# A change to a kernel

A Trainium2 kernel in raw Bass. Each change is traced through the code before it is run; then its result is given, and at the end why.

## The inputs

From the reference program:

~~~python
kernel_name = 'mk_decoder_postln_d1_seqx_r8_ef5c97'
~~~

The reference program's inputs, by name, type and shape:

~~~text
x: float32 [32, 128, 128]
ctx_1024: float32 [32, 77, 128]
L0_attn_in_proj_w: float32 [772, 128]
L0_attn_conv_w: float32 [512, 1, 4]
L0_attn_conv_b: float32 [512]
L0_attn_norm_w: float32 [256]
L0_attn_out_proj_w: float32 [128, 256]
L0_attn_dt_bias: float32 [4]
L0_attn_A_log: float32 [4]
L0_attn_D_param: float32 [4]
L0_xattn_Wq: float32 [128, 128]
L0_xattn_bq: float32 [128]
L0_xattn_Wk: float32 [128, 128]
L0_xattn_bk: float32 [128]
L0_xattn_Wv: float32 [128, 128]
L0_xattn_bv: float32 [128]
L0_ffn_keys: float32 [16, 128]
L0_ffn_w1: float32 [16, 512, 128]
L0_ffn_b1: float32 [16, 512]
L0_ffn_w2: float32 [16, 128, 512]
L0_ffn_b2: float32 [16, 128]
L0_ffn_rw: float32 [16, 128]
L0_ffn_rb: float32 [16]
~~~

## The kernel

This version passes the check below. Parts that the changes do not touch are left out, as marked.

~~~python
from contextlib import ExitStack
import numpy as np
import concourse.bass as bass
from concourse import mybir
F32 = mybir.dt.float32
F32R = mybir.dt.float32r
F16 = mybir.dt.float16
BF16 = mybir.dt.bfloat16
I32 = mybir.dt.int32
U32 = mybir.dt.uint32
ALU = mybir.AluOpType
ACT = mybir.ActivationFunctionType
AX_X = mybir.AxisListType.X
PE, ACTE, SPE = mybir.EngineType.PE, mybir.EngineType.Activation, mybir.EngineType.SP
P = 128
SEQS, L, D = 32, 128, 128
TOKENS = SEQS * L
LC = 77
HEADS, HD = 4, 64
INNER = HEADS * HD
CONV = INNER + 2 * P
TAPS = 4
PLAIN, TAPPED = (0, 1), (2, 3)
E, TOPK, FF = 16, 4, 512
NF = FF // P
EPS = 1e-5
GT = 4
GROUPS = SEQS // GT
GTOK = GT * L
PADT = 132
OFF = TAPS - 1
STEP = 256
# ... lines 33 to 46 left out
ROWS_RING, WD_RING, Y_RING, HID_RING = 8, 28, 16, 3
BATCH = 4
BATCH_SEMS = Y_RING // BATCH
PART_BUFS, TOTALS = 4, 3
REGION = TOKENS + STEP
MULTIPLES = TOKENS // P
ROW_W = 130
W_COL, DST_COL = 128, 129
W_SCALE = 64.0
# ... lines 56 to 62 stand in the diff
WORDS = PLANNED // WORD
def decoder_layer(nc, x, xT, ctxT, in_wT, conv_w, conv_wc, conv_b, norm_w, out_wT, dt_bias, a_log, d_param,
                  wq, bq, wk, bk, wv, bv, keysT, w1T, b1T, w2T, b2, rwT, rb, out):
    with ExitStack() as ctx:
        def sb(name, shape, dt=F32):
            return ctx.enter_context(nc.sbuf_tensor(name, shape, dt))
        def bank(name):
            return ctx.enter_context(nc.psum_tensor(name, [P, 512], F32))
        sems = {}
        def sem(name):
            if name not in sems:
                sems[name] = ctx.enter_context(nc.semaphore(name))
            return sems[name]
        def wait(eng, name, count):
            if not (isinstance(count, int) and count <= 0):
                eng.wait_ge(sem(name), count)
        def wait_load(eng, name, g, p):
            if p is None:
                wait(eng, name, 16 * g + 16)
            else:
                wait(eng, name, 8 * (g - p) + 16)
# ... lines 84 to 86 left out
        ident = sb("ident", [P, P])
        ident16 = sb("ident16", [P, P], F16)
        causal = sb("causal", [P, P])
        after = sb("after", [P, P])
# ... lines 91 to 104 left out
        conv_hi = sb("conv_hi", [P, TAPS, CONV], F32R)
        conv_lo = sb("conv_lo", [P, TAPS, CONV], F32R)
        z_hi = sb("z_hi", [P, INNER], F32R)
        z_lo = sb("z_lo", [P, INNER], F32R)
        convb = sb("convb", [P, 4])
        convb_half = sb("convb_half", [P, 4])
        tap_w = sb("tap_w", [P, 4, TAPS])
        tap_half = sb("tap_half", [P, 4, TAPS])
        out_wn = sb("out_wn", [P, 2, D])
        normw = sb("normw", [P, 2])
        dcol = sb("dcol", [P, 2])
        d_diag = sb("d_diag", [P, 2, P])
        dtb = sb("dtb", [P, HEADS])
        alog = sb("alog", [P, HEADS])
        a_exp = sb("a_exp", [P, HEADS])
        wq_s = sb("wq_s", [P, D])
        wk_s = sb("wk_s", [P, D])
        wv_n = sb("wv_n", [P, D])
        bq_s = sb("bq_s", [P, 1])
        bk_s = sb("bk_s", [P, 1])
        bv_n = sb("bv_n", [P, D])
        keys_s = sb("keys_s", [P, E])
        rw_s = sb("rw_s", [P, E])
        rb_s = sb("rb_s", [P, E])
        keys_sq = sb("keys_sq", [P, E])
        route_w = sb("route_w", [P, E])
        route_b = sb("route_b", [P, E])
        w_all = sb("w_all", [P, E, 4 * FF], F16)
        def w_views(w):
            lead = "p e" if len(w.shape) == 3 else "p"
            cut = (lambda a, b: w[:, :, a:b]) if len(w.shape) == 3 else (lambda a, b: w[:, a:b])
            return (cut(0, FF).rearrange(f"{lead} (f m) -> {lead} f m", m=P),
                    cut(FF, 2 * FF).rearrange(f"{lead} (f m) -> {lead} f m", m=P),
                    cut(2 * FF, 4 * FF).rearrange(f"{lead} (f a m) -> {lead} f a m", a=2, m=D))
        w1_hi, w1_lo, w2_16 = w_views(w_all[:, :, :])
        b1_s = sb("b1_s", [P, E, NF])
        b2_16 = sb("b2_16", [P, E, D], F16)
        ARENA = 11430
        arena = sb("arena", [P, ARENA])
        used = {"at": 0}
        def take(*shape):
            n = int(np.prod(shape))
            v = arena[:, used["at"]:used["at"] + n]
            used["at"] += n
            assert used["at"] <= ARENA, used["at"]
            if len(shape) == 2:
                v = v.rearrange("p (a b) -> p a b", b=shape[1])
# ... lines 152 to 168 stand in the diff
        th = [take(GTOK) for _ in range(2)]
        xbc = take(4, GTOK)
        z_gate = take(GT, INNER)
        xdt = take(GT, INNER)
        cb_masked = take(GT, L)
        decay = [take(HEADS, L) for _ in range(2)]
        gatedT = take(GT, 2, P)
        res1 = take(GT, D)
        x1_at = used["at"]
        x1 = [take(GT, D) for _ in range(2)]
        junk = take(INNER)
        kT_s = take(GT, LC)
        used["at"] = 0
# ... lines 182 to 185 left out
        assert used["at"] <= x1_at
        used["at"] = x1_at
# ... lines 188 to 206 left out
        assert used["at"] <= x1_at + GT * D
        used["at"] = x1_at + GT * D
        done_pairs = take(LATER, E)[0:1, :, :]
        done_singles = take(SINGLES, E)[0:1, :, :]
        used["at"] = 0
# ... lines 212 to 214 left out
        x2_back = [w[:, :, :].bitcast(F32).rearrange("p j (h c) -> p (j h) c", c=GT * D) for w in (conv_hi, conv_lo)]
        dta = sb("dta", [P, 2, SEQS * HEADS])
        dta_g = [sb(f"dta_g{p}", [P, 2, GT * HEADS]) for p in range(2)]
        xT_g = [sb(f"xT_g{p}", [P, GT, L]) for p in range(2)]
        x_hi = [sb(f"x_hi{p}", [P, GT, PADT], F32R) for p in range(2)]
        x_lo = [sb(f"x_lo{p}", [P, GT, PADT], F32R) for p in range(2)]
        adt = [sb(f"adt{h}", [P, 2 * HEADS, L]) for h in range(2)]
# ... lines 222 to 225 left out
        probT = sb("probT", [P, GT, L])
# ... lines 227 to 230 left out
        b2_stage = rows[0][0:1, :, :, :].rearrange("p t k w -> p (t k w)")[:, 0:E * D]
        b2_lo = rows[1][0:1, :, :, :].rearrange("p t k w -> p (t k w)")[:, 0:E * D // 2].bitcast(F16)
        staged = [rows[n // 2][:, :, :, :].rearrange("p t k w -> p (t k w)")[:, n % 2 * 2 * FF:(n % 2 + 1) * 2 * FF].bitcast(F16)
                  for n in range(STAGED)]
        w_stage = [sb(f"w_stage{p}", [P, FF]) for p in range(2)]
        over = x1T_s[0:1, 0:E * MULTIPLES].rearrange("p (e m) -> p e m", m=MULTIPLES)
        before_e = qT_s[0:1, 0:E * E].rearrange("p (a b) -> p a b", b=E)
        xgT = [w[:, STEP * n:STEP * (n + 1)].bitcast(F16).rearrange("p (a b) -> p a b", a=2)
               for w in (*(xT[:, :, :].rearrange("p t l -> p (t l)") for xT in xT_g), *w_stage) for n in range(2)]
        assert len(xgT) == ROWS_RING
# ... lines 241 to 308 left out
        DVE_LAST = (
# ... lines 310 to 312 left out
            ("scaled", 0), ("hid_second", 1), ("hid_first", 2), ("scaled", 1), ("hid_second", 2), ("top", 7),
            ("hid_first", 3), ("scaled", 2), ("hid_second", 3), ("chosen", 7), ("hid_first", 4), ("scaled", 3),
# ... lines 315 to 320 left out
        def group_loop(eng, parts_of, order):
            def iteration(g, p):
                for part, lag in order:
                    if isinstance(g, int) and not 0 <= g - lag < GROUPS:
# ... lines 325 to 328 left out
            with eng.Fori(FIRST_LOOPED // 2, (GROUPS - 1) // 2) as i:
# ... lines 330 to 335 left out
        def read_plan(plan, at, n, engine, max_val):
            _, values = nc.values_load_multi_w_load_instructions(
                plan[0:1, bass.ds(at, n)], engines=(engine,), min_val=0, max_val=max_val,
# ... lines 339 to 364 left out
            u = UNIT_AT.index(j)
            n, k = UNITS[u]
            return sum(p for p, _ in UNITS[:u]), n, PAIRS + sum(q for _, q in UNITS[:u]), k
        def read_unit(j, engine):
            pair, n, single, k = unit_entries(j)
            return of_unit(j, read_experts(pair, n, engine), read_experts(single, k, engine) if k else [])
        def w_half(layer, e, hl):
# ... lines 372 to 382 stand in the diff
            at = read_plan(pad_at, first, E // 2, engine, E * REGION - STEP)
            for e in range(E // 2):
                eng.dma_start(rows_dram[bass.ds(at[e], P), :], pad_rows[:, 0, :]).then_inc(sem("padded"), 16)
        @block.sync
# ... lines 387 to 410 stand in the diff
            load(wq_s[:, :], wq)
            load(wk_s[:, :], wk)
# ... lines 413 to 425 stand in the diff
            def load_ctx(g, p):
                wait(sp, "v_proj", g - 1)
                wait(sp, "k_proj", g - 1)
                sp.dma_start(ctx_s[p][:, :, 0:LC],
                             ctxT[:, bass.ds(GT * g, GT), :]).then_inc(sem(f"ctx_loaded{p}"), 16)
            def load_w(wT, first):
                def run(c, p):
                    for n in range(2):
                        wait(sp, "w_low", 4 * c + first + n - 1)
                        load(w_stage[n][:, :], wT[:, bass.ds(2 * c + n, 1), :].rearrange("d e f -> d (e f)"),
# ... lines 436 to 438 left out
            sp.wait_ge(sem("b2_split"), 2)
            load(b2_16[1:2, :, :].rearrange("p e d -> p (e d)"), b2_lo, "b2_moved")
            group_loop(sp, {"load_x": load_x, "load_w1": load_w(w1T, 0), "load_w2": load_w(w2T, 2), "load_ctx": load_ctx}, LOADS)
            for p in range(2):
                sp.wait_ge(sem(f"rows_sent{p}"), 16 * GT * TOPK * len(range(p, EARLY_GROUPS, 2)) + 16)
            sp.wait_ge(sem("plan"), EARLY_PLANNED)
            def load_block(j, cols, at):
                r, n = j % ROWS_RING, len(range(STEP)[cols])
                halves = rows_dram[bass.ds(at, n), 0:D].bitcast(F16).rearrange("r (a d) -> r a d", a=2)
                sp.dma_start(xgT[r][:, :, cols], halves, transpose=True).then_inc(sem(f"xg_loaded{r}"), 16)
                sp.dma_start(row_wd[j % WD_RING][:, cols.start // P:cols.stop // P, :],
                             rows_dram[bass.ds(at, n), W_COL:ROW_W].rearrange("(i p) w -> p i w", p=P)
                             ).then_inc(sem(f"xg_loaded{r}"), 16)
            def load_unit(first):
# ... lines 453 to 456 left out
                for j in range(first, first + len(rows_at)):
                    if j == ROWS_RING // 2:
                        sp.wait_ge(sem("w_low"), 2 * E)
                    if j >= ROWS_RING:
                        sp.wait_ge(sem("up"), 2 * (j - ROWS_RING) + 2)
                    if j >= WD_RING:
                        sp.wait_ge(parts_sem(j - WD_RING), parts_landed(j - WD_RING))
                    width = STEP // len(rows_at[j - first])
                    for h, at in enumerate(rows_at[j - first]):
                        load_block(j, slice(h * width, (h + 1) * width), at)
                    m = j + 3
                    if m < STEPS and two_experts(m):
                        if mixed_no(m) >= STAGED // HALVES:
                            sp.wait_ge(sem("down"), m - sum(UNITS[-1]) + HALVES + 1)
                        for e, place in zip(ex[m - first], staged_at(m)):
                            sp.dma_start(place, w_all[:, bass.ds(e, 1), :].rearrange("p e w -> p (e w)")
# ... lines 473 to 475 left out
            pad_experts(sp, SPE, 0)
            pad_experts(sp, SPE, E // 2)
            load_unit(UNIT_AT[2])
            sp.wait_ge(sem("padded"), 16 * E)
            for p in range(2):
                sp.wait_ge(sem(f"rows_sent{p}"), 16 * GT * TOPK * GROUPS // 2 + 16)
            sp.wait_ge(sem("plan"), N_PLAN)
# ... lines 483 to 485 left out
            sp.wait_ge(sem("counts"), 2)
            for p in range(2):
                sp.wait_ge(sem(f"x2_stored{p}"), 16 * (GROUPS // 2))
            for n in range(2):
                sp.dma_start(x2_back[n], x2_dram[n * GROUPS // 2:(n + 1) * GROUPS // 2, :, :].rearrange("g p n -> p g n")
                             ).then_inc(sem("x2_loaded"), 16)
            for j in range(STEPS - BATCH * BATCH_SEMS, STEPS, BATCH):
                sp.wait_ge(parts_sem(j), parts_landed(j))
            for f in range(GROUPS):
                if f >= PART_BUFS:
                    sp.wait_ge(sem("sum"), 2 * (f - PART_BUFS + 1))
                sp.dma_start(parts[f % PART_BUFS].rearrange("p t k d -> p (t k d)"), parts_v[f, :, :]
                             ).then_inc(sem(f"parts_loaded{f % PART_BUFS}"), 16)
            for p in range(2):
                sp.wait_ge(sem(f"stored{p}"), 16 * (GROUPS // 2))
        @block.gpsimd
        def _(pool):
            pool.memset(ident[:, :], 0.0).then_inc(sem("const0"), 1)
# ... lines 504 to 510 left out
            pool.memset(b2_16[:, :, :], 0.0).then_inc(c, 1)
# ... lines 512 to 516 left out
            for p in range(2):
                pool.memset(x_hi[p][:, :, :].bitcast(F32), 0.0).then_inc(c, 1)
                pool.memset(x_lo[p][:, :, :].bitcast(F32), 0.0).then_inc(c, 1)
# ... lines 520 to 531 left out
            for m in (ident, ident16):
# ... lines 533 to 536 left out
            pool.affine_select(out=after_f, in_=ones[:, :], compare_op=ALU.is_gt, fill=0.0, base=0,
                               pattern=[[-1, P]], channel_multiplier=1).then_inc(c, 1)
            pool.affine_select(out=before_f, in_=ones[:, :], compare_op=ALU.is_gt, fill=0.0, base=0,
# ... lines 540 to 546 left out
            def spread_adt(g, p, h):
# ... lines 548 to 550 left out
                col = dta_g[p][:, 1, 2 * HEADS * h:2 * HEADS * (h + 1)]
                pool.affine_select(out=adt[h][:, :, :], in_=col.unsqueeze(2).to_broadcast([P, 2 * HEADS, L]),
                                   compare_op=ALU.is_ge, fill=0.0, base=0,
                                   pattern=[[0, 2 * HEADS], [1, L]], channel_multiplier=-1
                                   ).then_inc(sem("adt"), 1)
            def inv_sqrt(n, src, name_in, count, name_out, done_count):
                wait(pool, name_in, count)
                pool.tensor_tensor(var_e[n][:, :], src, eps4[:, :], ALU.add).then_inc(sem(name_out + "_e"), 1)
# ... lines 559 to 562 left out
            for p in range(2):
                half = slice(p * P // 2, (p + 1) * P // 2)
# ... lines 565 to 573 left out
            def send_rows(c_, p, t):
# ... lines 575 to 577 left out
                wait(pool, "dst", 2 * c_ + 1)
# ... lines 579 to 586 left out
            def send_parts(j):
                pool.wait_ge(sem("y_scaled"), j + 1)
                gate()
                for h in range(HALVES):
                    dst = row_wd[j % WD_RING][:, h, 1:2].bitcast(U32)
                    pool.indirect_dma_start(parts_dram, bass.IndirectOffsetOnAxis(ap=dst, axis=0),
                                            y_s[j % Y_RING][:, h, :], None, bounds_check=limit, oob_is_err=False
                                            ).then_inc(parts_sem(j), 16)
            pool_parts = ({"adt0": lambda g, p: spread_adt(g, p, 0),
                           "adt1": lambda g, p: spread_adt(g, p, 1), "norm_y": norm_y, "norm_a": norm_a,
                           "norm_b": norm_b} | {f"send{t}": rows_of(t) for t in range(GT)} | {"parts": lambda j, p: send_parts(j)})
            group_loop(pool, pool_parts, POOL_ORDER)
            last_parts(pool_parts, POOL_LAST)
            for j in range(sum(part == "parts" for part, _ in POOL_LAST), STEPS):
                send_parts(j)
            for f in range(GROUPS):
# ... lines 603 to 629 stand in the diff
                    act.activation(xbc[:, c, :], front[c % 2][:, :], ACT.Identity, bias=convb_half[:, c:c + 1])
                    wait(act, "bc", len(TAPPED) * (g - 1) + TAPPED.index(c + 2) + 1)
                    act.activation(th[c % 2], front[c % 2][:, :], ACT.Tanh, bias=convb_half[:, c:c + 1]
                                   ).then_inc(sem("conv_tanh"), 1)
# ... lines 634 to 641 stand in the diff
                                   scale=tap_half[:, c, TAPS - 1:TAPS]).then_inc(sem("first_tap"), 1)
                return run
            def tap_tanh(c):
                def run(g, p):
                    wait(act, f"taps{c}", (TAPS - 1) * (g + 1))
                    wait(act, "xbc", len(PLAIN) * g + PLAIN.index(c - 2) + 1)
                    act.activation(th[c % 2], xbc[:, c, :], ACT.Tanh).then_inc(sem("tap_tanh"), 1)
                return run
            def z_tanh(h):
                def run(g, p):
                    wait(act, "gatedT_ps", 2 * g)
                    wait(act, "sumsq", GT * g)
                    wait(act, "z_proj", 2 * g + h + 1)
# ... lines 655 to 658 left out
            def decays(t):
                def run(g, p):
                    wait(act, "seg", GT * g + t + 1)
                    wait(act, "y", GT * g + t - 1)
                    act.activation(decay[t % 2], segs[t % 2][:, :].rearrange("p (h l) -> p h l", h=HEADS),
                                   ACT.Exp).then_inc(sem("decay"), 1)
                return run
            def sum_squares(g, p):
                wait(act, "rms", g)
                for t in range(GT):
                    wait(act, "gated", 2 * g + t // 2 + 1)
                    wait(act, "sumsq", GT * g + t)
                    act.activation(junk, z_gate[:, t, :], ACT.Square, scale=INNER ** -0.5,
                                   accum_out=ss[:, t:t + 1]).then_inc(sem("sumsq"), 1)
            def gate_T(g, p):
                wait(act, "mixed", g)
                for h in range(2):
                    wait(act, "gatedT_ps", 2 * g + h + 1)
                    act.activation(gatedT[:, 2 * h:2 * h + 2, :, :],
                                   mids[1 - h][:, :].rearrange("p (t c l) -> p t c l", t=2, c=2), ACT.Copy
# ... lines 679 to 684 left out
            def x1_T(b, p):
                wait(act, "x1T_ps", b + 1)
                wait(act, "q_proj", b)
                act.activation(x1T_s[:, :], late[0][:, :], ACT.Copy).then_inc(sem("x1T"), 1)
# ... lines 689 to 692 left out
            def softmax(b, p):
# ... lines 694 to 696 left out
                for t in range(GT):
                    act.activation(prob[:, t, :], late[0][:, t * LC:(t + 1) * LC], ACT.Exp,
                                   bias=neg_max[:, t:t + 1], accum_out=prob_sum[:, t:t + 1]
                                   ).then_inc(sem("prob"), 1)
            def prob_T(b, p):
                wait(act, "probT_ps", b + 1)
                wait(act, "attended", b)
                act.activation(probT[0:LC, :, :], late[1][0:LC, :].rearrange("p (t l) -> p t l", t=GT),
                               ACT.Copy).then_inc(sem("probT"), 1)
            def x2_T(c, p):
                wait(act, "x2T_ps", c + 1)
                wait(act, "logits", c)
                act.activation(x2T_s[:, :], late[0][:, :], ACT.Copy).then_inc(sem("x2T"), 1)
            def row_high(c, p):
                wait(act, "x2", c + 1)
                act.wait_ge(sem(f"rows_sent{p}"), 8 * GT * TOPK * (c - p) + 16)
                act.activation(rows[p][:, :, 0, 0:D // 2].bitcast(F16), x2[p][:, :, :], ACT.Copy
# ... lines 714 to 723 left out
                wait(act, "x1T_ps", g - 1)
                wait(act, "res2", GT * (g - 1))
                normalise(0, g, res1, x1[p], "x1")
            def norm1(b, p):
                if not isinstance(b, int) or b >= 2:
                    act.wait_ge(sem(f"x2_stored{p}"), 8 * (b - p))
                wait(act, "x2T_ps", b - 1)
                wait(act, "row_low", b - 1)
# ... lines 732 to 737 stand in the diff
                            "p (f m) -> p f m", m=P), ACT.Copy, scale=W_SCALE).then_inc(sem("w_high"), 1)
                return run
            def top_exp(c, p):
                wait(act, "top_diff", c + 1)
                wait(act, "row_w", c)
                act.activation(e4[:, :, :], d4[:, :, :], ACT.Exp).then_inc(sem("top_exp"), 1)
                wait(act, "row_low", c + 1)
                act.activation(rows[p][:, :, 1:TOPK, 0:D],
                               rows[p][:, :, 0:1, 0:D].to_broadcast([P, GT, TOPK - 1, D]), ACT.Copy
                               ).then_inc(sem("row_copies"), 1)
            def gelus(j, ex):
                p = j % 2
                wait(act, "hid_low", 2 * (j - 1))
                for f in range(NF):
                    act.wait_ge(sem("up"), 2 * j + f // 2 + 1)
                    for n, e in enumerate(ex):
                        width = STEP // len(ex)
                        at = (f % 2) * STEP + n * width
                        ins = act.activation(hid[p][:, f, n * width:(n + 1) * width],
                                             banks[2 * p + f // 2][:, at:at + width], ACT.Gelu,
                                             bias=b1_s[:, bass.ds(e, 1), f:f + 1].rearrange("p e f -> p (e f)"),
                                             scale=1.0 / W_SCALE)
                    ins.then_inc(sem("hidden"), 1)
                    if f == 1:
                        wait(act, "down", j - HID_RING + 1)
                        act.wait_ge(sem("hidden"), NF * j + 2)
                        act.activation(hid16[j % HID_RING][:, 0:2, 0, :], hid[p][:, 0:2, :], ACT.Copy
# ... lines 765 to 774 left out
            act_parts = ({"split_x": split_x, "norm0": norm0, "norm1": norm1, "gate_T_out": gate_T, "x2_T_out": x2_T, "row_high": row_high,
# ... lines 776 to 778 left out
                       | {f"silu{c}": silu(c) for c in PLAIN} | {f"first_tap{c}": first_tap(c) for c in TAPPED}
                       | {f"tap_tanh{c}": tap_tanh(c) for c in TAPPED} | {f"z_tanh{h}": z_tanh(h) for h in range(2)}
# ... lines 781 to 785 left out
            def norm_out(f, p):
                act.wait_ge(sem("neg_mean"), f + 1)
                if not isinstance(f, int) or f >= 2:
# ... lines 789 to 794 left out
                act.dma_start(out[bass.ds(GT * f, GT), :, :].rearrange("s l d -> l s d"), y_out[p]
                              ).then_inc(sem(f"stored{p}"), 16)
            for f in range(GROUPS):
                norm_out(f, f % 2)
        @block.vector
        def _(dve):
            v = nc.vector
# ... lines 802 to 832 stand in the diff
            v.tensor_tensor(dt3[:, 0, :, :], dtv, dtb[:, :].unsqueeze(1).to_broadcast([P, SEQS, HEADS]), ALU.add
                            ).then_inc(sem("dt_done"), 1)
# ... lines 835 to 841 stand in the diff
            dve.wait_ge(sem("dt_done"), 4)
            v.scalar_tensor_tensor(dtw[:, 6, :], dtw[:, 5, :], 0.0, dtw[:, 2, :], ALU.is_equal, ALU.mult
                                   ).then_inc(sem("dt_done"), 1)
            v.tensor_scalar(dtw[:, 7, :], dtw[:, 5, :], 1e-30, None, ALU.max).then_inc(sem("dt_done"), 1)
            dve.wait_ge(sem("dt_done"), 6)
            v.reciprocal(dtw[:, 5, :], dtw[:, 7, :]).then_inc(sem("dt_done"), 1)
            dve.wait_ge(sem("dt_done"), 7)
            v.tensor_tensor(dtw[:, 7, :], dtw[:, 5, :], dtw[:, 2, :], ALU.mult).then_inc(sem("dt_done"), 1)
            dve.wait_ge(sem("dt_done"), 8)
            dve.wait_ge(sem("dt_act"), 3)
            v.tensor_tensor(dtw[:, 5, :], dtw[:, 7, :], dtw[:, 4, :], ALU.mult).then_inc(sem("dt_done"), 1)
            dve.wait_ge(sem("dt_done"), 9)
            v.tensor_tensor(dtw[:, 7, :], dtw[:, 5, :], dtw[:, 6, :], ALU.add).then_inc(sem("dt_done"), 1)
            dve.wait_ge(sem("dt_done"), 10)
# ... lines 856 to 878 stand in the diff
            def silu(c):
                def run(g, p):
                    wait(dve, "conv_tanh", len(PLAIN) * g + PLAIN.index(c) + 1)
                    v.scalar_tensor_tensor(xbc[:, c, :], th[c % 2], 1.0, xbc[:, c, :], ALU.add, ALU.mult
                                           ).then_inc(sem("xbc"), 1)
                return run
            def taps(c):
                def run(g, p):
                    wait(dve, "first_tap", len(TAPPED) * g + TAPPED.index(c) + 1)
                    out_all = xbc[:, c, :].rearrange("p (t l) -> p t l", t=GT)
                    raw = segs[c % 2][:, :].rearrange("p (t l) -> p t l", t=GT)
                    for n, j in enumerate(range(TAPS - 2, -1, -1)):
                        late_by = TAPS - 1 - j
                        wait(dve, f"taps{c}", (TAPS - 1) * g + n)
                        v.scalar_tensor_tensor(out_all[:, :, late_by:L], raw[:, :, 0:L - late_by],
                                               tap_half[:, c, j:j + 1], out_all[:, :, late_by:L], ALU.mult, ALU.add
                                               ).then_inc(sem(f"taps{c}"), 1)
                return run
            def tapped_silu(c):
                def run(g, p):
                    wait(dve, "tap_tanh", len(TAPPED) * g + TAPPED.index(c) + 1)
# ... lines 900 to 909 left out
            def times_dt(g, p):
                if isinstance(g, int) and g == 0:
                    dve.wait_ge(sem("keys_norm"), 1)
                    v.tensor_tensor(route_b[:, :], rb_s[:, :], late[1][:, 0:E], ALU.subtract
# ... lines 914 to 916 left out
                for h in range(2):
                    wait(dve, "x_turned", 2 * g + h + 1)
                    dtc = dta_g[p][:, 0, 2 * HEADS * h:2 * HEADS * (h + 1)]
                    v.tensor_tensor(xdt[:, 2 * h:2 * h + 2, :].rearrange("p t (h n) -> p (t h) n", n=HD),
                                    front[h][:, :].rearrange("p (a n) -> p a n", n=HD),
                                    dtc.unsqueeze(2).to_broadcast([P, 2 * HEADS, HD]), ALU.mult
                                    ).then_inc(sem("xdt"), 1)
            def mask_cb(g, p):
                wait(dve, "cb", g + 1)
                v.tensor_tensor(cb_masked, mids[0][:, :].rearrange("p (t l) -> p t l", t=GT),
                                causal[:, :].unsqueeze(1).to_broadcast([P, GT, L]), ALU.mult
                                ).then_inc(sem("cb_masked"), 1)
            def mix(t):
                def run(g, p):
                    wait(dve, "cb_masked", g + 1)
                    wait(dve, "decay", GT * g + t + 1)
                    v.tensor_tensor(decay[t % 2], decay[t % 2],
                                    cb_masked[:, t:t + 1, :].to_broadcast([P, HEADS, L]), ALU.mult
# ... lines 935 to 1002 left out
            def top_experts(c, p):
# ... lines 1004 to 1021 left out
                v.tensor_tensor(d4[:, :, :], top8[:, :, 0:TOPK], top8[:, :, 0:1].to_broadcast([P, GT, TOPK]),
                                ALU.subtract).then_inc(sem("top_diff"), 1)
            def chosen(c, p):
                wait(dve, "idx8", c + 1)
                v.tensor_copy(idx_f[:, :, :], idx8[:, :, 0:TOPK]).then_inc(sem("choice"), 1)
                wait(dve, "dst", 2 * c)
                v.tensor_scalar(rows[p][:, :, :, DST_COL].bitcast(U32),
                                dst_of[p][:, :].rearrange("p (t k) -> p t k", k=TOPK), 0.0, None, ALU.add
                                ).then_inc(sem("dst"), 1)
                v.tensor_scalar(dst_of[1 - p][:, :], dst_of[p][:, :], float(GTOK * TOPK), None, ALU.add
                                ).then_inc(sem("dst"), 1)
# ... lines 1033 to 1043 left out
            def weights(c, p):
# ... lines 1045 to 1180 left out
            def scaled(j):
# ... lines 1182 to 1185 left out
                v.tensor_tensor(y_s[q], banks[4 + j % 2][:, 0:HALVES * D].rearrange("p (i d) -> p i d", i=HALVES),
                                row_wd[r][:, :, 0:1].to_broadcast([P, HALVES, D]), ALU.mult
                                ).then_inc(sem("y_scaled"), 1)
            dve_parts = ({"early_plan": early_plan, "dt": group_dt, "x_low": x_low, "xdt": times_dt, "cb_masked": mask_cb, "res1": residual1,
                             "shift0": shift_of(0), "shift1": shift_of(1), "v_out": v_out, "neg_max": row_max, "res2": residual2,
                             "w1_low": w_low(0), "w2_low": w_low(2), "top": top_experts, "chosen": chosen,
                             "weight": weights, "slots": slots, "positions": positions}
                       | {f"xbc{c}": silu(c) for c in PLAIN} | {f"taps{c}": taps(c) for c in TAPPED}
                       | {f"bc{c}": tapped_silu(c) for c in TAPPED} | {f"z_gate{h}": z_gates(h) for h in range(2)}
                       | {f"mix{t}": mix(t) for t in range(GT)} | {f"gate{h}": gates(h) for h in range(2)} | {"hid_first": lambda j, p: hid_first(j), "hid_second": lambda j, p: hid_second(j),
                          "scaled": lambda j, p: scaled(j)})
# ... lines 1197 to 1199 left out
            for j in range(begun, STEPS + 1):
                if j < STEPS:
                    hid_first(j)
                scaled(j - 1)
# ... lines 1204 to 1229 left out
            def neg_means(f, p):
                dve.wait_ge(sem("mv2"), f + 1)
                dve.wait_ge(sem("rstd2"), f + 1)
                if not isinstance(f, int) or f >= 2:
# ... lines 1234 to 1236 left out
            def summed(f, p):
                sum_parts(f, p)
                if not isinstance(f, int) or f >= 1:
# ... lines 1240 to 1245 left out
        def _(pe):
            mm = nc.tensor.matmul
            def three(ps, lhi, llo, rhi, rlo, start=True, stop=True):
                mm(ps, lhi, rlo, start=start, stop=False)
                mm(ps, llo, rhi, start=False, stop=False)
                return mm(ps, lhi, rhi, start=False, stop=stop)
            pe.wait_ge(sem("xT_loaded"), 64)
            pe.wait_ge(sem("in_w_loaded"), 16)
            for n in range(SEQS):
# ... lines 1255 to 1261 stand in the diff
                        wait(pe, "x_hi", g + 1)
                        wait(pe, "x_lo", g + 1)
                    wait(pe, "xdt", 2 * (g - 1) + c % 2 + 1)
                    ps = front[c % 2][:, :]
                    w = slice(c * P, (c + 1) * P)
                    for j in range(TAPS):
                        ins = three(ps, conv_hi[:, j, w], conv_lo[:, j, w], x_hi[p][:, :, j:j + L],
                                    x_lo[p][:, :, j:j + L], start=(j == 0), stop=(j == TAPS - 1))
                    ins.then_inc(sem("conv"), 1)
                return run
            def project(c):
                def run(g, p):
                    wait(pe, "x_hi", g + 1)
                    wait(pe, "x_lo", g + 1)
                    wait(pe, "decay", GT * g - 1 + c % 2)
                    w = slice(c * P, (c + 1) * P)
                    three(segs[c % 2][:, :], conv_hi[:, TAPS - 1, w], conv_lo[:, TAPS - 1, w],
                          x_hi[p][:, :, OFF:OFF + L], x_lo[p][:, :, OFF:OFF + L]).then_inc(sem("proj"), 1)
                return run
            def z_proj(h):
                def run(g, p):
                    wait(pe, "conv_tanh", len(PLAIN) * g + h + 1)
                    for t in (2 * h, 2 * h + 1):
                        ins = three(front[h][:, (t % 2) * INNER:(t % 2 + 1) * INNER],
                                    x_hi[p][:, t, OFF:OFF + L], x_lo[p][:, t, OFF:OFF + L],
                                    z_hi[:, :], z_lo[:, :])
                    ins.then_inc(sem("z_proj"), 1)
                return run
            def turn_x(g, p):
# ... lines 1291 to 1297 stand in the diff
                    for t in (2 * h, 2 * h + 1):
                        for c in range(2):
                            at = (t % 2) * INNER + c * P
                            ins = nc.tensor.transpose(front[h][:, at:at + P], xbc[:, c, t * L:(t + 1) * L],
                                                      ident[:, :])
                    ins.then_inc(sem("x_turned"), 1)
            def segments(t):
                def run(g, p):
                    wait(pe, "adt", 2 * g + t // 2 + 1)
                    wait(pe, "decay", GT * g + t - 1)
                    if t < 2:
                        wait(pe, f"taps{TAPPED[t]}", (TAPS - 1) * (g + 1))
                    hs = slice(HEADS * (t % 2), HEADS * (t % 2 + 1))
                    mm(segs[t % 2][:, :], after[:, :], adt[t // 2][:, hs, :], start=True, stop=True).then_inc(sem("seg"), 1)
                return run
            def pair_products(g, p):
                wait(pe, "bc", len(TAPPED) * (g + 1))
                wait(pe, "gatedT", 2 * g)
                for t in range(GT):
                    ts = slice(t * L, (t + 1) * L)
                    ins = mm(mids[0][:, ts], xbc[:, 2, ts], xbc[:, 3, ts], start=True, stop=True)
                ins.then_inc(sem("cb"), 1)
            def outputs(t):
                def run(g, p):
# ... lines 1322 to 1328 left out
                    for c in range(2):
                        at = (t % 2) * INNER + c * P
                        mm(ps[:, at:at + P], xbc[:, c, t * L:(t + 1) * L], d_diag[:, c, :], start=True, stop=False)
                        for h in (2 * c, 2 * c + 1):
                            at = (t % 2) * INNER + h * HD
                            ins = mm(ps[:, at:at + HD], decay[t % 2][:, h, :], xdt[:, t, h * HD:(h + 1) * HD],
# ... lines 1335 to 1337 left out
            def gate_T(h):
                def run(g, p):
                    wait(pe, "gated", 2 * g + h + 1)
                    for t in (2 * h, 2 * h + 1):
                        for c in range(2):
                            at = (t % 2) * INNER + c * P
                            ins = nc.tensor.transpose(mids[1 - h][:, at:at + P], z_gate[:, t, c * P:(c + 1) * P],
                                                      ident[:, :])
                    ins.then_inc(sem("gatedT_ps"), 1)
                return run
            def mixed(g, p):
                wait(pe, "gatedT", 2 * g + 2)
                for t in range(GT):
                    for c in range(2):
                        ins = mm(mids[1][:, t * D:(t + 1) * D], gatedT[:, t, c, :], out_wn[:, c, :],
# ... lines 1353 to 1360 left out
            def v_proj(b, p):
                wait(pe, "x2T", b)
                for t in range(GT):
                    ins = mm(late[0][0:LC, t * D:(t + 1) * D], ctx_s[p][:, t, 0:LC], wv_n[:, :],
# ... lines 1365 to 1436 left out
            def up(j, ex):
# ... lines 1438 to 1443 left out
                for f in range(NF):
                    wait(pe, "hidden", NF * (j - 2) + 2 * (f // 2) + 2)
                    for h in range(len(ex)):
                        wh, wl, _ = weights_of(j, ex, h)
                        at = (f % 2) * STEP + h * width
# ... lines 1449 to 1505 left out
def kernel(x, ctx_1024, L0_attn_in_proj_w, L0_attn_conv_w, L0_attn_conv_b, L0_attn_norm_w, L0_attn_out_proj_w,
# ... lines 1507 to 1515 left out
    (xx, cc, inw, cw, cb, nw, ow, dtb, al, dp, wq, bq, wk, bk, wv, bv, keys, w1, b1, w2, b2, rw, rb) = a
    laid = dict(
        x=xx, xT=xx.reshape(TOKENS, D).T, ctxT=cc.transpose(2, 0, 1), in_wT=inw.T,
        conv_w=cw.reshape(CONV, TAPS).T.reshape(-1), conv_wc=cw.reshape(4, P, TAPS).transpose(1, 0, 2), conv_b=cb.reshape(4, P).T, norm_w=nw.reshape(2, P).T,
        out_wT=ow.T.reshape(2, P, D).transpose(1, 0, 2), dt_bias=dtb, a_log=al, d_param=dp,
# ... lines 1521 to 1533 left out
~~~

## The check

Each version is built for the chip and then run in the instruction-level simulator with its race detector on. The run must end, and the outputs must be finite and agree with the reference within bounds. A version can fail by a data race, a semaphore race, a deadlock, NaN or inf, wrong values, a read of memory that it has not written, or a refusal by the build. The simulator fills memory that was never written with NaN and refuses most reads of bytes that still belong to an earlier tile.

## Change 1, to the kernel above

~~~diff
--- before.py
+++ after.py
@@ -56,7 +56,9 @@
 SKIP_DST = 1 << 20
 NORM_FACT = float(1.0 / np.sqrt(np.float32(D)))
 N_CONST = 26
-N_WEIGHTS = 20
+FIRST_STAGED = 6
+N_WEIGHTS = 18
+PLAIN_W = len(PLAIN) * P
 N_SCALED = 9
 EARLY_PLANNED, PADS_PLANNED, N_PLAN = 18, 21, 57
 WORD = 4
@@ -152,17 +154,25 @@
             if len(shape) == 3:
                 v = v.rearrange("p (a b c) -> p a b c", b=shape[1], c=shape[2])
             return v
-        in_w = take(CONV + INNER + HEADS)
-        conv_wb = take(TAPS, CONV)
-        conv_f = take(TAPS, CONV)
-        z_half = take(INNER)
-        xT_all = take(SEQS, L)
-        dtw = take(8, SEQS * HEADS)
-        after_f = take(P)
-        before_f = take(P)
-        out_w = take(2, D)
-        wv_s = take(D)
-        bv_s = take(D)
+        in_order = w_all[:, FIRST_STAGED:E, :].rearrange("p e w -> p (e w)").bitcast(F32)
+        staged_at_start = {"at": 0}
+        def take_start(*shape):
+            n, at = int(np.prod(shape)), staged_at_start["at"]
+            staged_at_start["at"] += n
+            assert staged_at_start["at"] <= (E - FIRST_STAGED) * 2 * FF
+            v = in_order[:, at:at + n]
+            return v if len(shape) == 1 else v.rearrange("p (a b) -> p a b", b=shape[1])
+        in_w = take_start(CONV + INNER + HEADS)
+        conv_wb = take_start(TAPS, PLAIN_W)
+        conv_f = take_start(TAPS, PLAIN_W)
+        z_half = take_start(INNER)
+        xT_all = take_start(SEQS, L)
+        dtw = take_start(8, SEQS * HEADS)
+        after_f = take_start(P)
+        before_f = take_start(P)
+        out_w = take_start(2, D)
+        wv_s = take_start(D)
+        bv_s = take_start(D)
         used["at"] = 0
         x_tok = [take(GT, D) for _ in range(2)]
         ctx_s = [take(GT, LC + 1) for _ in range(2)]
@@ -372,11 +382,10 @@
             if layer == 0:
                 return (w1_hi, w1_lo)[hl][:, bass.ds(e, 1), :, :].rearrange("p e f m -> p (e f) m")
             return w2_16[:, bass.ds(e, 1), :, hl, :].rearrange("p e f m -> p (e f) m")
-        def arena_free(eng):
+        def staging_free(eng):
             eng.wait_ge(sem("dt_proj"), 1)
-            eng.wait_ge(sem("masks_and_mixer"), 4)
+            eng.wait_ge(sem("masks_and_mixer"), 5)
             eng.wait_ge(sem("dt_done"), 12)
-            eng.wait_ge(sem("masks_and_mixer"), 2)
             eng.wait_ge(sem("scaled"), N_SCALED)
         def pad_experts(eng, engine, first):
             eng.wait_ge(sem("plan"), PADS_PLANNED)
@@ -387,24 +396,16 @@
         def _(sp):
             def load(dst, src, name="weights"):
                 sp.dma_start(dst, src).then_inc(sem(name), 16)
+            load(conv_wb, conv_w.rearrange("(j c) -> j c", j=TAPS)[:, 0:PLAIN_W].partition_broadcast(P), "conv_w_loaded")
+            load(b2_stage, b2, "b2_loaded")
             for q in range(4):
                 n = SEQS // 4
                 load(xT_all[:, n * q:n * q + n, :],
                      xT[:, n * L * q:n * L * (q + 1)].rearrange("d (s l) -> d s l", l=L), "xT_loaded")
-            load(conv_wb.rearrange("p j c -> p (j c)"), conv_w.partition_broadcast(P), "conv_w_loaded")
             xT3 = xT.rearrange("d (s l) -> d s l", l=L)
-            load(xT_g[0][:, :, :], xT3[:, 0:GT, :], "xT_loaded0")
-            load(dtb[:, :], dt_bias.partition_broadcast(P))
-            load(alog[:, :], a_log.partition_broadcast(P))
             load(convb[:, :], conv_b)
             load(tap_w[:, :, :], conv_wc)
-            load(out_w, out_wT)
             load(normw[:, :], norm_w)
-            for h in range(HEADS):
-                load(dcol[HD * (h % 2):HD * (h % 2) + HD, h // 2:h // 2 + 1],
-                     d_param[h:h + 1].partition_broadcast(HD))
-            load(wv_s, wv)
-            load(bv_s, bv.partition_broadcast(P))
             load(keys_s[:, :], keysT)
             load(rw_s[:, :], rwT)
             load(rb_s[:, :], rb.partition_broadcast(P))
@@ -413,13 +414,13 @@
             load(bq_s[:, :], bq)
             load(bk_s[:, :], bk)
             load(b1_s[:, :, :], b1T)
-            load(b2_stage, b2, "b2_loaded")
+            for h in range(HEADS):
+                load(dcol[HD * (h % 2):HD * (h % 2) + HD, h // 2:h // 2 + 1],
+                     d_param[h:h + 1].partition_broadcast(HD))
             def load_x(g, p):
                 if not isinstance(g, int) or g > 0:
                     wait(sp, "x_lo", g - 1)
                     load(xT_g[p][:, :, :], xT3[:, bass.ds(GT * g, GT), :], f"xT_loaded{p}")
-                if isinstance(g, int) and g <= 1:
-                    arena_free(sp)
                 wait(sp, "res1", GT * (g - 1))
                 sp.dma_start(x_tok[p], x[bass.ds(GT * g, GT), :, :].rearrange("s l d -> l s d")
                              ).then_inc(sem(f"x_loaded{p}"), 16)
@@ -603,27 +604,36 @@
                 inv_sqrt(f % TOTALS, mv[f % TOTALS][:, :, 1], "mv2", f + 1, "rstd2", f + 1)
         @block.scalar
         def _(act):
-            act.dma_start(in_w, in_wT).then_inc(sem("in_w_loaded"), 16)
+            def load(dst, src, name="weights"):
+                act.dma_start(dst, src).then_inc(sem(name), 16)
+            load(in_w, in_wT, "in_w_loaded")
+            load(xT_g[0][:, :, :], xT.rearrange("d (s l) -> d s l", l=L)[:, 0:GT, :], "xT_loaded0")
+            load(dtb[:, :], dt_bias.partition_broadcast(P), "dt_w_loaded")
+            load(alog[:, :], a_log.partition_broadcast(P), "dt_w_loaded")
+            load(out_w, out_wT)
+            load(wv_s, wv)
+            load(bv_s, bv.partition_broadcast(P))
             def split_x(g, p):
                 wait_load(act, f"xT_loaded{p}", g, p)
                 wait(act, "z_proj", 2 * (g - 1))
                 wait(act, "x_lo", g - 1)
                 act.activation(x_hi[p][:, :, OFF:OFF + L], xT_g[p][:, :, :], ACT.Copy).then_inc(sem("x_hi"), 1)
+            act.wait_ge(sem("dt_w_loaded"), 32)
+            act.activation(a_exp[:, :], alog[:, :], ACT.Exp).then_inc(sem("dt_act"), 1)
             act.wait_ge(sem("constants"), N_CONST)
-            act.wait_ge(sem("mixer_w"), 2 + len(TAPPED))
-            act.activation(conv_hi[:, :, :], conv_f, ACT.Copy).then_inc(sem("mixer_high"), 1)
             split_x(0, 0)
             act.wait_ge(sem("mixer_w"), 1)
             act.activation(z_hi[:, :], z_half, ACT.Copy).then_inc(sem("mixer_high"), 1)
+            act.activation(conv_hi[:, TAPS - 1, PLAIN_W:CONV], in_w[:, INNER + PLAIN_W:INNER + CONV], ACT.Copy
+                           ).then_inc(sem("mixer_high"), 1)
+            act.wait_ge(sem("mixer_w"), 2)
+            act.activation(conv_hi[:, :, 0:PLAIN_W], conv_f, ACT.Copy).then_inc(sem("mixer_high"), 1)
             act.wait_ge(sem("dt_done"), 2)
             act.activation(dtw[:, 2, :], dtw[:, 1, :], ACT.Exp).then_inc(sem("dt_act"), 1)
-            act.activation(a_exp[:, :], alog[:, :], ACT.Exp).then_inc(sem("dt_act"), 1)
             act.wait_ge(sem("dt_done"), 3)
             act.activation(dtw[:, 4, :], dtw[:, 3, :], ACT.Ln).then_inc(sem("dt_act"), 1)
             def silu(c):
                 def run(g, p):
-                    if isinstance(g, int) and g == 0 and c == PLAIN[0]:
-                        arena_free(act)
                     if c == PLAIN[0]:
                         wait(act, "y", GT * g)
                     wait(act, "conv", len(PLAIN) * g + PLAIN.index(c) + 1)
@@ -634,8 +644,6 @@
                 return run
             def first_tap(c):
                 def run(g, p):
-                    if isinstance(g, int) and g == 0:
-                        arena_free(act)
                     wait(act, "y", GT * g)
                     wait(act, "proj", len(TAPPED) * g + TAPPED.index(c) + 1)
                     act.activation(xbc[:, c, :], segs[c % 2][:, :], ACT.Identity, bias=convb_half[:, c:c + 1],
@@ -732,6 +740,8 @@
                 normalise(1, b, res2, x2[p], "x2")
             def w_high(first):
                 def run(c, p):
+                    if isinstance(c, int) and c == FIRST_STAGED // 2 - 1:
+                        staging_free(act)
                     for n in range(2):
                         act.wait_ge(sem(f"w_loaded{n}"), 16 * (2 * c + first // 2 + 1))
                         act.activation(w_half(first, 2 * c + n, 0), w_stage[n][:, :].rearrange(
@@ -802,31 +812,32 @@
             dve.wait_ge(sem("in_w_loaded"), 16)
             dve.wait_ge(sem("conv_w_loaded"), 16)
             v.tensor_scalar(z_half, in_w[:, 0:INNER], 0.5, None, ALU.mult).then_inc(sem("mixer_w"), 1)
-            v.scalar_tensor_tensor(conv_f, conv_wb, 0.5, in_w[:, INNER:INNER + CONV].unsqueeze(1).to_broadcast(
-                [P, TAPS, CONV]), ALU.mult, ALU.mult).then_inc(sem("mixer_w"), 1)
-            dve.wait_ge(sem("mixer_w"), 2)
-            for c in TAPPED:
-                v.tensor_copy(conv_f[:, TAPS - 1, c * P:(c + 1) * P], in_w[:, INNER + c * P:INNER + (c + 1) * P]
-                              ).then_inc(sem("mixer_w"), 1)
+            v.scalar_tensor_tensor(conv_f, conv_wb, 0.5, in_w[:, INNER:INNER + PLAIN_W].unsqueeze(1).to_broadcast(
+                [P, TAPS, PLAIN_W]), ALU.mult, ALU.mult).then_inc(sem("mixer_w"), 1)
             dve.wait_ge(sem("constants"), N_CONST)
             v.tensor_copy(after[:, :], after_f).then_inc(sem("masks_and_mixer"), 1)
             v.tensor_copy(before16[:, :], before_f).then_inc(sem("masks_and_mixer"), 1)
+            def x_low(g, p):
+                wait(dve, "x_hi", g + 1)
+                wait(dve, "z_proj", 2 * (g - 1))
+                v.tensor_tensor(x_lo[p][:, :, OFF:OFF + L], xT_g[p][:, :, :],
+                                x_hi[p][:, :, OFF:OFF + L].bitcast(F32), ALU.subtract).then_inc(sem("x_lo"), 1)
+            x_low(0, 0)
             dve.wait_ge(sem("mixer_high"), 1)
-            v.tensor_tensor(conv_lo[:, :, :], conv_f, conv_hi[:, :, :].bitcast(F32), ALU.subtract
+            v.tensor_tensor(z_lo[:, :], z_half, z_hi[:, :].bitcast(F32), ALU.subtract).then_inc(sem("masks_and_mixer"), 1)
+            dve.wait_ge(sem("mixer_high"), 2)
+            tapped = slice(PLAIN_W, CONV)
+            v.tensor_tensor(conv_lo[:, TAPS - 1, tapped], in_w[:, INNER + PLAIN_W:INNER + CONV],
+                            conv_hi[:, TAPS - 1, tapped].bitcast(F32), ALU.subtract).then_inc(sem("masks_and_mixer"), 1)
+            dve.wait_ge(sem("mixer_high"), 3)
+            v.tensor_tensor(conv_lo[:, :, 0:PLAIN_W], conv_f, conv_hi[:, :, 0:PLAIN_W].bitcast(F32), ALU.subtract
                             ).then_inc(sem("masks_and_mixer"), 1)
-            dve.wait_ge(sem("mixer_high"), 2)
-            v.tensor_tensor(z_lo[:, :], z_half, z_hi[:, :].bitcast(F32), ALU.subtract).then_inc(sem("masks_and_mixer"), 1)
-            dve.wait_ge(sem("weights"), 16 * N_WEIGHTS)
-            s = sem("scaled")
-            v.tensor_scalar(convb_half[:, :], convb[:, :], 0.5, None, ALU.mult).then_inc(s, 1)
-            v.tensor_scalar(tap_half[:, :, :], tap_w[:, :, :], 0.5, None, ALU.mult).then_inc(s, 1)
-            for c in range(2):
-                v.tensor_scalar(out_wn[:, c, :], out_w[:, c, :], normw[:, c:c + 1], None, ALU.mult).then_inc(s, 1)
-                v.tensor_scalar(d_diag[:, c, :], ident[:, :], dcol[:, c:c + 1], None, ALU.mult).then_inc(s, 1)
-            v.tensor_scalar(wv_n[:, :], wv_s, NORM_FACT, None, ALU.mult).then_inc(s, 1)
-            v.tensor_scalar(bv_n[:, :], bv_s, NORM_FACT, None, ALU.mult).then_inc(s, 1)
-            v.scalar_tensor_tensor(route_w[:, :], keys_s[:, :], 2.0, rw_s[:, :], ALU.mult, ALU.add).then_inc(s, 1)
-            v.tensor_tensor(keys_sq[:, :], keys_s[:, :], keys_s[:, :], ALU.mult).then_inc(sem("keys_sq"), 1)
+            dve.wait_ge(sem("b2_loaded"), 16)
+            b2_hi = b2_16[0:1, :, :].rearrange("p e d -> p (e d)")
+            v.tensor_scalar(b2_hi, b2_stage, W_SCALE, None, ALU.mult).then_inc(sem("b2_split"), 1)
+            dve.wait_ge(sem("b2_split"), 1)
+            v.scalar_tensor_tensor(b2_lo, b2_stage, W_SCALE, b2_hi, ALU.mult, ALU.subtract).then_inc(sem("b2_split"), 1)
+            dve.wait_ge(sem("dt_w_loaded"), 32)
             dve.wait_ge(sem("dt_proj"), 1)
             dtv = late[0][:, 0:SEQS * HEADS].rearrange("p (s h) -> p s h", h=HEADS)
             dt3 = dtw.rearrange("p n (s h) -> p n s h", h=HEADS)
@@ -835,7 +846,7 @@
             dve.wait_ge(sem("dt_done"), 1)
             v.scalar_tensor_tensor(dtw[:, 1, :], dtw[:, 0, :], -1.0, dtw[:, 0, :], ALU.mult, ALU.min
                                    ).then_inc(sem("dt_done"), 1)
-            dve.wait_ge(sem("dt_act"), 1)
+            dve.wait_ge(sem("dt_act"), 2)
             v.tensor_scalar(dtw[:, 3, :], dtw[:, 2, :], 1.0, None, ALU.add).then_inc(sem("dt_done"), 1)
             dve.wait_ge(sem("dt_done"), 3)
             v.tensor_scalar(dtw[:, 5, :], dtw[:, 3, :], -1.0, None, ALU.add).then_inc(sem("dt_done"), 1)
@@ -856,23 +867,24 @@
             v.scalar_tensor_tensor(dta[:, 0, :], dtw[:, 0, :], 0.0, dtw[:, 7, :], ALU.max, ALU.add
                                    ).then_inc(sem("dt_done"), 1)
             dve.wait_ge(sem("dt_done"), 11)
-            dve.wait_ge(sem("dt_act"), 2)
             v.scalar_tensor_tensor(dta[:, 1, :].rearrange("p (s h) -> p s h", h=HEADS),
                                    dta[:, 0, :].rearrange("p (s h) -> p s h", h=HEADS), -1.0,
                                    a_exp[:, :].unsqueeze(1).to_broadcast([P, SEQS, HEADS]), ALU.mult, ALU.mult
                                    ).then_inc(sem("dt_done"), 1)
-            dve.wait_ge(sem("b2_loaded"), 16)
-            b2_hi = b2_16[0:1, :, :].rearrange("p e d -> p (e d)")
-            v.tensor_scalar(b2_hi, b2_stage, W_SCALE, None, ALU.mult).then_inc(sem("b2_split"), 1)
-            dve.wait_ge(sem("b2_split"), 1)
-            v.scalar_tensor_tensor(b2_lo, b2_stage, W_SCALE, b2_hi, ALU.mult, ALU.subtract).then_inc(sem("b2_split"), 1)
-            def x_low(g, p):
-                wait(dve, "x_hi", g + 1)
-                wait(dve, "z_proj", 2 * (g - 1))
-                v.tensor_tensor(x_lo[p][:, :, OFF:OFF + L], xT_g[p][:, :, :],
-                                x_hi[p][:, :, OFF:OFF + L].bitcast(F32), ALU.subtract).then_inc(sem("x_lo"), 1)
-            x_low(0, 0)
+            dve.wait_ge(sem("weights"), 16 * N_WEIGHTS)
+            s = sem("scaled")
+            v.tensor_scalar(convb_half[:, :], convb[:, :], 0.5, None, ALU.mult).then_inc(s, 1)
+            v.tensor_scalar(tap_half[:, :, :], tap_w[:, :, :], 0.5, None, ALU.mult).then_inc(s, 1)
+            for c in range(2):
+                v.tensor_scalar(out_wn[:, c, :], out_w[:, c, :], normw[:, c:c + 1], None, ALU.mult).then_inc(s, 1)
+                v.tensor_scalar(d_diag[:, c, :], ident[:, :], dcol[:, c:c + 1], None, ALU.mult).then_inc(s, 1)
+            v.tensor_scalar(wv_n[:, :], wv_s, NORM_FACT, None, ALU.mult).then_inc(s, 1)
+            v.tensor_scalar(bv_n[:, :], bv_s, NORM_FACT, None, ALU.mult).then_inc(s, 1)
+            v.scalar_tensor_tensor(route_w[:, :], keys_s[:, :], 2.0, rw_s[:, :], ALU.mult, ALU.add).then_inc(s, 1)
+            v.tensor_tensor(keys_sq[:, :], keys_s[:, :], keys_s[:, :], ALU.mult).then_inc(sem("keys_sq"), 1)
             def group_dt(g, p):
+                if isinstance(g, int) and g == 0:
+                    dve.wait_ge(sem("dt_done"), 12)
                 wait(dve, "adt", 2 * (g - 1))
                 v.tensor_copy(dta_g[p][:, :, :], dta[:, :, bass.ds(GT * HEADS * g, GT * HEADS)]
                               ).then_inc(sem("dta_g"), 1)
@@ -1255,7 +1267,7 @@
                 ins = mm(late[0][:, HEADS * n:HEADS * (n + 1)], xT_all[:, n, :], in_w[:, INNER + CONV:],
                          start=True, stop=True)
             ins.then_inc(sem("dt_proj"), 1)
-            pe.wait_ge(sem("masks_and_mixer"), 4)
+            pe.wait_ge(sem("masks_and_mixer"), 5)
             def conv(c):
                 def run(g, p):
                     if c == PLAIN[0]:
@@ -1291,7 +1303,7 @@
                 if isinstance(g, int) and g == 0:
                     pe.wait_ge(sem("keys_sq"), 1)
                     mm(late[1][:, 0:E], ones[:, :], keys_sq[:, :], start=True, stop=True).then_inc(sem("keys_norm"), 1)
-                    arena_free(pe)
+                    pe.wait_ge(sem("dt_done"), 1)
                 wait(pe, "xbc", len(PLAIN) * (g + 1))
                 for h in range(2):
                     wait(pe, "z_gate", 2 * g + h + 1)
~~~

### Trace

1. The diff, hunk by hunk.
   - Constants: `N_WEIGHTS` 20→18; `FIRST_STAGED = 6` and `PLAIN_W = 256` are new.
   - Start buffers (`in_w` through `bv_s`) leave `arena` for an fp32 view of `w_all`, experts 6..15. `conv_wb` and `conv_f` shrink to 256 channels.
   - `arena_free` becomes `staging_free`, with `masks_and_mixer` at 5.
   - SP: loads reordered, some moved to ACT, the `arena_free(sp)` call removed.
   - ACT: new loads, `dt_w_loaded`, `a_exp` first, `conv_hi` written in two pieces; `arena_free(act)` removed from `silu` and `first_tap`; `staging_free(act)` added to `w_high`.
   - DVE: `x_low(0, 0)` and the b2 split move up; the `scaled` block moves after the dt chain.
   - PE: waits for `masks_and_mixer` 5; `arena_free(pe)` becomes `dt_done` 1.

2. Does the new staging fit? In fp32 words: 772 + 1024 + 1024 + 256 + 4096 + 1024 + 128 + 128 + 256 + 128 + 128 = 8964. The assert allows 10·2·512 = 10240, and `w_all[:, 6:16, :]` is 10·2048 fp16, which is 10240 fp32 words. It fits.

3. Do the load counts agree? Default-name loads on SP: `convb`, `tap_w`, `normw` (3), keys, rw, rb (6), wq, wk (8), bq, bk, b1 (11), four `dcol` (15). ACT adds `out_w`, `wv_s`, `bv_s`: 18. The wait is for 16·18 = 288, the full total, so mixing two queues leaves no ambiguity. `dt_w_loaded` gets 32 from two loads, and both waits ask for 32.

4. `xT_loaded0` now takes its first 16 from ACT and later ones from SP. SP's load for g=2 first meets `wait(sp, "x_lo", g - 1)`, that is `x_lo` ≥ 1, which follows `split_x(0, 0)` and its wait for 16. The increments are ordered.

5. Are the narrowed conv weights fully written where read? `conv(c)` for c in 0, 1 reads columns 0:256 of all taps: `conv_hi[:, :, 0:PLAIN_W]` and the matching `conv_lo`. `project` for c in 2, 3 reads tap 3, columns 256:512, from `in_w[:, 512:768]`. Both regions are written. PE waits for `masks_and_mixer` 5: `after`, `before16`, `z_lo`, tapped `conv_lo`, plain `conv_lo`. `mixer_high` runs z, tapped, plain as 1, 2, 3, which matches DVE's waits.

6. dt chain: `dt_act` is now `a_exp` 1, `dtw[:, 2]` 2, Ln 3. DVE waits 2 before `dtw[:, 3]` and 3 before reading `dtw[:, 4]`. The later read of `a_exp` is covered by that 3. ACT's read of `alog` has the `dt_w_loaded` wait. The early b2 write into `b2_16` follows `constants` N_CONST, hence Pool's memset. `x_low(0, 0)` also follows that wait, so the memset of `x_lo` is ordered.

7. Overwriting the staging: `w_high` reaches experts 6 and 7 at c = 3, and `staging_free(act)` runs at c = 2, earlier on ACT. It waits for `dt_proj`, mixer 5, `dt_done` 12 and `scaled` 9, which cover readers on PE and DVE. The `w_low` body and loop order are left out.

8. What did the removed `arena_free(act)` carry? Among its waits was `eng.wait_ge(sem("scaled"), N_SCALED)`. The `scaled` block writes `convb_half` and `tap_half` on DVE. ACT reads `bias=convb_half[:, c:c + 1]` in `silu`, and `convb_half` plus `scale=tap_half[...]` in `first_tap`. Does another wait order these?

9. `silu(0)`, g = 0: `wait(act, "y", 0)` is skipped; then `conv` ≥ 1. PE's `conv` at g = 0 needs mixer 5, `x_hi` 1 and `x_lo` 1, and its `xdt` waits are for −1 and 0, hence skipped. Before the change `x_low(0, 0)` stood after the `scaled` block on DVE; now it stands before the dt chain, and all five mixer increments precede `scaled` too. So `conv` = 1 says nothing about `convb_half`.

10. `first_tap(2)`, g = 0: `y` 0 is skipped, then `proj` ≥ 1. `project` waits for `x_hi`, `x_lo` and a `decay` count of −1. Nothing there mentions `scaled`. ACT's own preceding wait, `dt_done` 3, comes well before the block, which additionally waits for 288 on `weights`.

11. Could the hidden part order close both indirectly? Two routes lead from after `scaled` back to ACT: `keys_sq` through PE's `turn_x`, and `dta_g` → `adt` → `seg` → `decay`. `turn_x` needs `xbc` from `silu` and `z_gate`, whose `z_proj` needs `silu`'s `conv_tanh`; so `silu` cannot depend on it. `segments` for t < 2 needs `taps`, which needs `first_tap`; so `first_tap` cannot lie behind `decay`. Were `silu` placed behind `decays`, `first_tap` would precede it, and `project` could not then stand behind `turn_x` without a cycle. At least one reader therefore stays uncovered in any order. `staging_free(act)` in `w_high` at c = 2 belongs to a later part of the pipeline. ACT's lines just before its group loop are left out; the removed calls were the printed guard.

12. Could queue order help? The Trainium skill's architecture overview says engines run in parallel and synchronise only through semaphores. DVE writing `convb_half` and ACT reading it are different engines, with no printed path between them.

13. The replaced PE wait is sound for PSUM: `dt_done` 1 ends DVE's read of `late[0]`. PE's later reads of `out_wn` and `d_diag` stand after `keys_sq`, the last DVE operation of the block. SP's removed wait protected the arena, which no longer holds start data.

14. Weighing: staging, counts and mixer splits close. The open fault is the lost `scaled` wait combined with `x_low(0, 0)` moving ahead: ACT's first reads of `convb_half` and `tap_half` are unordered with DVE's writes. On an unlucky schedule the same read meets never-written bytes (NaN), but the lack of order holds on every schedule. The forecast is a data race; a read of unwritten memory is second.

Verdict before the run: it fails with a data race (chance of passing: 8 in 100).

### Result

The version read memory that it had not written, or went out of bounds.

~~~text
RuntimeError: Attempt to read data for sbuf tensor convb_half (id: 30) accessed memory that's uninitialized
~~~

## Trying a fix

Steps 8 to 10 found this fault. The message's `convb_half` is the `bias` read in `silu` and `first_tap`, reached before DVE's first `scaled` operation writes it. ACT needs `scaled` at 2, which also covers `tap_half`; both readers get the wait, since their order is left out.

~~~diff
--- before.py
+++ after.py
@@ -637,4 +637,6 @@
                     if c == PLAIN[0]:
                         wait(act, "y", GT * g)
+                    if isinstance(g, int) and g == 0 and c == PLAIN[0]:
+                        act.wait_ge(sem("scaled"), 2)
                     wait(act, "conv", len(PLAIN) * g + PLAIN.index(c) + 1)
                     act.activation(xbc[:, c, :], front[c % 2][:, :], ACT.Identity, bias=convb_half[:, c:c + 1])
@@ -646,4 +648,6 @@
                 def run(g, p):
                     wait(act, "y", GT * g)
+                    if isinstance(g, int) and g == 0:
+                        act.wait_ge(sem("scaled"), 2)
                     wait(act, "proj", len(TAPPED) * g + TAPPED.index(c) + 1)
                     act.activation(xbc[:, c, :], segs[c % 2][:, :], ACT.Identity, bias=convb_half[:, c:c + 1],
~~~

The first two `scaled` increments belong to `convb_half` and `tap_half`, so count 2 orders both reads; `taps` inherits the order through `first_tap`. No deadlock is expected: DVE reaches the block using only loads, `dt_proj` and ACT operations issued before its group loop. The remaining risk is a second lost order among the moved buffers, above all whether `staging_free` at `c` = 2 is emitted and precedes every overwrite in the left-out order. A pass is likely. Chance of passing: 85 in 100.

The patched version passed the check.

The run confirms that the two waits suffice in the simulator; the patched version was not run on a chip. The patch cures the fault: ACT's first `silu` or `first_tap` waits for the first two operations of the moved block. `silu(1)` gets no wait of its own, so the patch rests on the left-out ACT order placing `silu(0)` or a `first_tap` before it. Neither hunk was tested alone; one wait after ACT's Ln would also serve. The forecast's "using only loads" is false: DVE also needs Pool's `constants` at `N_CONST`.

## Why change 1 failed

The deciding rule is the Trainium skill's: engines run in parallel and synchronise only through semaphores. Before the change, `arena_free(act)` stood ahead of both readers at group 0 and waited for `scaled` 9. `x_low(0, 0)` also followed the block in DVE's queue, so `x_lo` rose later than the writes were issued. A chip could likewise use a stale bias.

The trace in hindsight. Steps 8 to 10 and 12 reach the cause. Step 11's "Two routes" is false. SP's `load_w` waits for `w_low`, which by its name DVE's group loop raises, and ACT's `w_high` waits for that load. A `w_high` placed ahead of both readers could therefore cover them, so the printed lines do not prove "in any order"; the run shows that the left-out order did not cover the read of `convb_half`. Step 14 picks the wrong report. It says "On an unlucky schedule the same read meets never-written bytes" and ranks a race first, without comparing the two paths. ACT itself stands behind its Ln, which waits for `dt_done` 3, as step 10 notes. PE needs only `dt_proj`, the mixer and split results, which precede the dt chain, and a few matmuls. From `dt_done` 3 DVE still has nine dt operations and the `weights` wait before the block. With one write ever, a read that comes first finds unwritten memory; the printed order pointed to that.

Step 13 lets `keys_sq`, "the last DVE operation of the block", stand for `d_diag` and `out_wn`. The patched version gives PE no wait on `scaled` and passed, so the run shows no fault there.

To carry over. When a change removes a wait helper or moves the producer later on its engine, check each reader for another wait on that producer. If the buffer is written only once, compare both paths from their last common semaphore: a reader that arrives first meets unwritten memory.
